# Quantised context product, MX feed-forward, grouped cross-attention, and second gated feed-forward

A Trainium2 kernel in raw Bass, and a series of changes to it. Each change is traced through the code, then its result is given.

The kernel runs hand-placed instruction streams on `sp`, `pe`, `act`, `pool` and `dve`, ordered against each other by counted semaphores. A first phase projects the context into keys and values that go to `k_scr` and `v_scr`, while weight chunks are block-scaled, rounded into `mx_q`, written to `mx_w`, transposed through PSUM bank 0 and kept in `WT`. Layer 0 adds a quantised context product and a feed-forward (`gate_up`, `turn_inter`, `down`) to `X`, with the last five key projections (`LATE_KEYS`) fitted into PSUM banks named by `LATE_BANK`. Layer 1 is cross-attention over 32 heads and 8 key groups: every engine runs `unit(U, u, g)` with static units at both ends and a `Fori` over `g` from 1 to 6, each unit mixing scores, probabilities, values, queries and output projection of different units. A second feed-forward accumulates over 11 slices.

## The inputs

The reference program's inputs, by name, type and shape:

~~~text
x: float32 [2, 256, 512]
ctx_4096: float32 [2, 512, 512]
mask_BxSxS2_ff0: float32 [2, 256, 512]
L0_xattn_x1_scale: float32 [1]
L0_xattn_x1_zp: float32 [1]
L0_xattn_x2_scale: float32 [1]
L0_xattn_x2_zp: float32 [1]
L0_ffn_w_gate: float32 [1376, 512]
L0_ffn_w_up: float32 [1376, 512]
L0_ffn_w_down: float32 [512, 1376]
L1_xattn_wq: float32 [512, 4096]
L1_xattn_wk: float32 [512, 1024]
L1_xattn_wv: float32 [512, 1024]
L1_xattn_wo: float32 [4096, 512]
L1_ffn_gate_w: float32 [1376, 512]
L1_ffn_up_w: float32 [1376, 512]
L1_ffn_down_w: float32 [512, 1376]
L1_ffn_gate_scale: float32 []
L1_ffn_up_scale: float32 []
L1_ffn_down_scale: float32 []
~~~

## The kernel

This version passes the check below. Parts that the changes do not touch are left out, as marked.

~~~python
from contextlib import ExitStack
import numpy as np
import concourse.bass as bass
from concourse import mybir
ALU = mybir.AluOpType
ACT = mybir.ActivationFunctionType
AX = mybir.AxisListType
F32 = mybir.dt.float32
F32R = mybir.dt.float32r
BF16 = mybir.dt.bfloat16
FP8 = mybir.dt.float8e4
U32 = mybir.dt.uint32
U16 = mybir.dt.uint16
I32 = mybir.dt.int32
P = 128
BATCH, SEQ, D, CTX = 2, 256, 512, 512
TOK = BATCH * SEQ
NT = TOK // P
KD = D // P
CTOK = BATCH * CTX
NCT = CTOK // P
NH, NKV, DH = 32, 8, 128
INTER = 1376
NI = -(-INTER // P)
IPAD = NI * P
BLK = 32
NMX = 3 * NI
MXT = 4
NFULL = NMX // MXT
NCH = NFULL + 1
CH = MXT * D
ROW_BANKS = ([4, 5, 0, 7], [4, 5, 6, 7])
STEPS = (
    ([("v", 0, 0), ("v", 1, 0), ("v", 2, 0), ("v", 3, 0)], [("k", 0, 1)]),
    ([("v", 0, 1), ("v", 1, 1)], [("k", 1, 0)]),
    ([("k", 1, 1), ("v", 2, 1)], [("k", 2, 0)]),
    ([("v", 3, 1), ("k", 2, 1)], [("v", 4, 0)]),
    ([("v", 4, 1), ("k", 3, 0)], [("k", 3, 1)]),
    ([("v", 5, 0), ("v", 5, 1)], [("k", 4, 0)]),
    ([("k", 4, 1), ("v", 6, 0)], [("v", 6, 1)]),
    ([("v", 7, 0), ("v", 7, 1)], [("k", 5, 0)]),
)
LATE_KEYS = ((5, 1), (6, 0), (6, 1), (7, 0), (7, 1))
LATE_BANK = (3, 6, 2, 1, 3)
VALUES = [unit[1:] for step in STEPS for part in step for unit in part if unit[0] == "v"]
KEYS_AT = {1: 2, 3: 3, 4: 4, 5: 5}
Q_AT, L0_AT = 1, 4
EXP_MASK = 0x7F800000
ROUND = 1.5 * 2.0 ** 23
LIFT = 2.0 ** 22
FLOOR = 1.5 * 2.0 ** 20
HALF = 2 * D
NSLOT = 4
NRAW = 3
ROTATE = (5, 6, 7)
LIFT_BANK = (1, 3)
NUNIT = NH * BATCH // 2
NTILE = 4
BIG = 3.0e38
class Tally:
    def __init__(self, sem):
        self.sem, self.n = sem, 0
    def mark(self, instruction):
        instruction.then_inc(self.sem, 1)
        self.n += 1
def after(eng, sem, value):
    if isinstance(value, int) and value <= 0:
        return
    eng.wait_ge(sem, value)
def first_keys(g):
    return isinstance(g, int) and g == 0
def within(index, count):
    return not isinstance(index, int) or 0 <= index < count
def build(nc, x, ctx_rows, ctx_cols, mask, scalars, ident, rope_k, rope_q, mxw, mxw_last,
          wk, wv, wq, wo, gate_w, up_w, down_w, k_scr, v_scr, out):
    with ExitStack() as ctx:
        def sem(name):
            return ctx.enter_context(nc.semaphore(name))
        def sb(name, shape, dt, scope=ctx):
            return scope.enter_context(nc.sbuf_tensor(name, shape, dt))
        ps = ctx.enter_context(nc.psum_tensor("ps", [P, 8 * 512], F32))
        psb = ps[:].bitcast(BF16)
        def bank(n, cols=512):
            return ps[:, n * 512:n * 512 + cols]
        def query_bank(head):
            return bank(7 if isinstance(head, int) and head == 1 else 6)
        def project_bank(V, i):
            return bank(6 if isinstance(V, int) and V == NUNIT - 1 and i == 1 else 7)
        def bank16(n, cols):
            return psb[:, n * 1024:n * 1024 + cols]
        X = sb("X", [P, NT, D], F32)
        ropeK = sb("ropeK", [P, 2, CTX], F32)
        xhat = sb("xhat", [P, NT, D], F32)
        idf = sb("idf", [P, P], F32)
# ... lines 95 to 103 left out
        with ExitStack() as a:
            ctxT = sb("ctxT", [P, KD, CTOK], F32, a)
            wk_sb = sb("wk_sb", [P, 2, KD, DH], F32, a)
            k_st = sb("k_st", [P, NSLOT, CTX], F32, a)
            wv_sb = sb("wv_sb", [P, KD, NKV * DH], F32, a)
            v_st = sb("v_st", [P, NSLOT, 512], F32, a)
            mx_raw = sb("mx_raw", [P, NRAW, CH], F32, a)
            mx_w = sb("mx_w", [P, 2, CH], BF16, a)
# ... lines 112 to 116 left out
            WT = sb("WT", [P, NMX, D], BF16, a)
# ... lines 118 to 232 left out
        def rotating(unit):
            return ROTATE[place[unit] % len(ROTATE)]
        def keys_out(i, b):
            n = 2 * i + b
            return (k_roped, n + 1) if i == 0 else (k_copied, n - 1)
# ... lines 238 to 248 left out
        def _(sp):
# ... lines 250 to 255 left out
            def k_load(i):
                after(sp, k_sums, 2 * (i - 1))
                sp.dma_start(wk_sb[:, i % 2], wk[i]).then_inc(wk_in[i % 2], 16)
            def key_store(i, b):
                slot = (2 * i + b) % NSLOT
                sp.wait_ge(*keys_out(i, b))
                sp.dma_start(k_scr[i, b], k_st[:, slot]).then_inc(k_stored[slot], 16)
            def value_store(i, n):
                seq = VALUES.index((i, n))
                sp.wait_ge(v_copied, seq + 1)
                sp.dma_start(v_scr[4 * n:4 * n + 4, :, i].rearrange("g p c -> p g c"),
                             v_st[:, seq % NSLOT].rearrange("p (g c) -> p g c", g=4)).then_inc(v_stored[seq % NSLOT], 16)
            def stores(units):
                for kind, i, j in units:
# ... lines 270 to 273 left out
            def ctxT_load(b):
                sp.dma_start(ctxT[:, :, b * CTX:(b + 1) * CTX], ctx_cols[:, b * CTX:(b + 1) * CTX].rearrange("(k p) c -> p k c", p=P)).then_inc(ctxT_in[b], 16)
            def wv_load(n):
                sp.dma_start(wv_sb[:, :, n * 512:(n + 1) * 512],
                             wv[:, n * 512:(n + 1) * 512].rearrange("(k p) c -> p k c", p=P)).then_inc(wv_in[n], 16)
# ... lines 279 to 285 left out
            mx_load(1)
            sp.dma_start(ropeK[:], rope_k).then_inc(rk_in, 16)
            ctxT_load(1)
            mx_load(2)
# ... lines 290 to 303 left out
            sp.wait_ge(mx_turned, 2 * NFULL + 1)
            for slot in range(NSLOT):
                sp.wait_ge(k_stored[slot], 16 * ((11 - slot + NSLOT - 1) // NSLOT))
                sp.wait_ge(v_stored[slot], 16 * 2 * NCT // NSLOT)
            def wq_load(h, par):
                if within(h, NH):
                    after(sp, wq_split, h - 1)
                    sp.dma_start(wq_raw[:, par], wq[bass.ds(h, 1)].rearrange("o p k c -> (o p) k c")).then_inc(wq_in[par], 16)
            def wo_load(h, par):
                if within(h, NH):
                    after(sp, wo_split, h - 1)
                    sp.dma_start(wo_raw[:, par], wo[bass.ds(h, 1)].rearrange("o p c -> (o p) c")).then_inc(wo_in[par], 16)
            def keys_load(g, b):
                if within(g, NKV):
                    after(sp, k_split, 2 * (g - 1) + b + 1)
                    rows = k_scr[bass.ds(g, 1), b].rearrange("o p c -> (o p) c")
                    sp.dma_start(kr[:, b], rows).then_inc(kr_in[b], 16)
                    if not first_keys(g):
                        sp.dma_start(kr_swp[0:64, b], rows[64:128]).then_inc(kr_in[b], 16)
                        sp.dma_start(kr_swp[64:128, b], rows[0:64]).then_inc(kr_in[b], 16)
            def values_load(g, b):
                if within(g, NKV):
                    after(sp, v_split, 2 * (g - 1) + b + 1)
                    sp.dma_start(vr[:, b], v_scr[bass.ds(g, 1), :, 4 * b:4 * b + 4].rearrange("o p t c -> (o p) t c")).then_inc(vr_in[b], 16)
            def unit(U, u, g):
                wq_load(U + 4, u % 2)
                wo_load(U, u % 2)
                if u == 1:
                    keys_load(g + 1, 0)
                if u == 2:
                    keys_load(g + 1, 1)
                    values_load(g + 1, 0)
                if u == 3:
                    values_load(g + 1, 1)
# ... lines 338 to 344 left out
            values_load(0, 1)
            wq_load(2, 0)
            wq_load(3, 1)
            k_load(7)
            for i, b in LATE_KEYS[:4]:
                key_store(i, b)
            sp.wait_ge(ffn0_done, NT)
            for U in range(4):
                unit(U, U, 0)
                if U == 0:
                    key_store(*LATE_KEYS[4])
            for slot in range(NSLOT):
                sp.wait_ge(k_stored[slot], 16 * 2 * NKV // NSLOT)
            with sp.Fori(1, NKV - 1) as g:
                for u in range(4):
                    unit(4 * g + u, u, g)
            for U in range(NUNIT - 4, NUNIT):
                unit(U, U % 4, NKV - 1)
            def ffn_load(c, p):
                if within(c, NI):
                    after(sp, fw_split, 2 * c - 2)
                    for m, w in enumerate((gate_w, up_w, down_w)):
                        sp.dma_start(ffn_raw[:, p, m], w[bass.ds(c, 1)].rearrange("o p c -> (o p) c")).then_inc(fw_in[p], 16)
            sp.wait_ge(ffn0_done, NT)
            for c in range(2):
# ... lines 370 to 380 left out
        def _(pe):
            mm = nc.tensor.matmul
            def take(unit):
# ... lines 384 to 386 left out
                return rotating(unit)
            def turn_quantised(turn):
                for h in range(2):
                    n = take(("q", turn, h))
                    for k in range(2):
                        for t in range(NT):
                            last = nc.tensor.transpose(bank16(n, HALF)[:, k * TOK + t * P:k * TOK + (t + 1) * P],
                                                       q1[:, t, (2 * h + k) * P:(2 * h + k + 1) * P], idb[:])
                    last.then_inc(q1_turned, 1)
            def attention0(b):
                pe.wait_ge(q2_ready, b + 1)
                n = take(("l", b, 0))
                for k in range(KD):
                    last = mm(bank(n), ones[:], q2[:, 4 * b + k], start=(k == 0), stop=(k == KD - 1))
                last.then_inc(l0_sums, 1)
                for t in range(2):
                    n = take(("l", b, t + 1))
                    for k in range(KD):
                        last = mm(bank(n), q1T[:, k, (2 * b + t) * P:(2 * b + t + 1) * P], q2[:, 4 * b + k], start=(k == 0), stop=(k == KD - 1))
                    last.then_inc(l0_sums, 1)
            def mx_turn(i, h):
                pe.wait_ge(mx_ready, i + 1)
                after(pe, mx_kept, 2 * i + h)
                for t in range(1 if i == NFULL else 2):
                    for k in range(KD):
                        lo = t * D + k * P
                        last = nc.tensor.transpose(bank16(0, HALF)[:, lo:lo + P],
                                                   mx_w[:, i % 2, h * HALF + lo:h * HALF + lo + P], idb[:])
                last.then_inc(mx_turned, 1)
            def key_part(i, b, n, parts):
                for k in parts:
                    last = mm(bank(n), wk_sb[:, i % 2, k], ctxT[:, k, b * CTX:(b + 1) * CTX], start=(k == 0), stop=(k == KD - 1))
                if parts[-1] == KD - 1:
                    last.then_inc(k_sums, 1)
# ... lines 421 to 433 left out
            def project_context(units):
                for kind, i, j in units:
                    n = take((kind, i, j))
                    if kind == "k":
                        keys(i, j, n)
                    else:
                        values(i, j, n)
            keys(0, 0, 0)
            for i in range(NFULL):
                project_context(STEPS[i][0])
                if i == 1:
                    pe.wait_ge(consts_ready, 2)
                    pe.wait_ge(k_roped, 1)
                if i > 0:
                    mx_turn(i - 1, 0)
                project_context(STEPS[i][1])
                if i > 0:
                    mx_turn(i - 1, 1)
                if i == Q_AT:
                    pe.wait_ge(q1_ready, NT)
                    turn_quantised(0)
                if i == L0_AT - 1:
                    pe.wait_ge(q1T_ready, 2)
                    attention0(0)
                if i == L0_AT:
                    attention0(1)
            pe.wait_ge(q1_ready, NT + 1)
            turn_quantised(1)
            pe.wait_ge(q1T_ready, 4)
            pe.wait_ge(mx_free, 2 * NFULL)
            pe.wait_ge(mx_kept, 12)
            slices = [(0, 4), (4, 8), (8, 11)]
            def gate_up(t):
                for c, (lo, hi) in enumerate(slices):
                    n = 3 * t + c
                    after(pe, inter_ready, n - 1)
                    w = (hi - lo) * P
                    for m in range(2):
                        for k in range(KD):
                            last = mm(bank(4 + 2 * (n % 2) + m, w).rearrange("p (t c) -> p t c", c=P), q1T[:, k, t * P:(t + 1) * P],
                                      WT[:, m * NI + lo:m * NI + hi, k * P:(k + 1) * P], start=(k == 0), stop=(k == KD - 1))
                    last.then_inc(gu_sums, 1)
            def turn_inter(t):
                pe.wait_ge(intq_ready, t + 1)
                after(pe, intT_ready, t)
                for c in range(NI):
                    last = nc.tensor.transpose(bank16(0, IPAD)[:, c * P:(c + 1) * P], int_q[:, t % 2, c * P:(c + 1) * P], idb[:])
                last.then_inc(intq_turned, 1)
            def late_keys(n, parts):
                i, b = LATE_KEYS[n]
                if parts[0] == 0:
                    pe.wait_ge(wk_in[i % 2], 16 * (i // 2 + 1))
                    if n == 1:
                        pe.wait_ge(inter_ready, 3 * NT)
                    if n == 2:
                        pe.wait_ge(ffn0_done, 3)
                    if n == 3:
                        pe.wait_ge(intT_ready, NT)
                    if n == 4:
                        pe.wait_ge(ffn0_done, 4)
                key_part(i, b, LATE_BANK[n], parts)
            def down(t):
                pe.wait_ge(intT_ready, t + 1)
                if t == 1:
                    pe.wait_ge(*keys_out(*LATE_KEYS[0]))
                after(pe, ffn0_done, t - 1)
                for c in range(NI):
                    last = mm(bank(2 + t % 2), int_T[:, t % 2, c * P:(c + 1) * P], WT[:, 2 * NI + c], start=(c == 0), stop=(c == NI - 1))
                last.then_inc(down_sums, 1)
            gate_up(0)
            late_keys(0, range(0, 2))
            mx_turn(NFULL - 1, 0)
            mx_turn(NFULL - 1, 1)
            gate_up(1)
            mx_turn(NFULL, 0)
            late_keys(0, range(2, 4))
            pe.wait_ge(mx_kept, 2 * NFULL + 1)
            turn_inter(0)
            for t in range(2, NT):
                gate_up(t)
                down(t - 2)
                turn_inter(t - 1)
            late_keys(1, range(0, 2))
            down(NT - 2)
# ... lines 518 to 531 left out
            def three(out_ap, left, right, first, final):
                mm(out_ap, left[0], right[0], start=first, stop=False)
                mm(out_ap, left[0], right[1], start=False, stop=False)
                return mm(out_ap, left[1], right[0], start=False, stop=final)
            turn_rows(2, ROW_BANKS[0])
            def score(U, u, j, g):
                if not within(U, NUNIT):
                    return
                b, n, pair, hh = u % 2, 4 * U + j, (u // 2) % 2, j // 2
# ... lines 541 to 544 left out
                after(pe, exps, n - 1)
                if isinstance(U, int) and n == 1:
                    pe.wait_ge(*keys_out(*LATE_KEYS[3]))
                cols = slice(b * SEQ + (j % 2) * P, b * SEQ + (j % 2) * P + P)
                three(bank(j % 2), [qt[:, pair, hh, s, cols] for s in range(2)], [kt[:, s, b] for s in range(2)],
                      True, True).then_inc(scores, 1)
            def turn_probs(U, u, j):
                V, v, i = (U, u, j - 3) if j == 3 else (U - 1, (u - 1) % 4, j + 1)
                if not within(V, NUNIT):
                    return
                n = 4 * V + i
                pe.wait_ge(probs, n + 1)
                after(pe, p_split, n - 1)
                if isinstance(V, int) and n < 2:
                    pe.wait_ge(*keys_out(*LATE_KEYS[2 + 2 * n]))
                for k in range(4):
                    last = nc.tensor.transpose(bank(2 + i % 2)[:, k * P:(k + 1) * P], prob[:, i, k * P:(k + 1) * P], idf[:])
                last.then_inc(p_turned, 1)
            def weigh(U, u, j, g):
                V, v, k = (U - 1, (u - 1) % 4, 0) if j == 3 else (U - 2, (u - 2) % 4, j + 1)
                if not within(V, NUNIT):
                    return
                b = v % 2
                if k == 0:
                    pe.wait_ge(p_split, 4 * V + 4)
                    after(pe, o_split, V - 1)
                    if v < 2:
# ... lines 572 to 575 left out
                    last.then_inc(pv_sums, 1)
            def query(U, u, j):
                H, par = U + 3, (u + 1) % 2
                if not within(H, NH) or j == 0:
                    return
                if j == 1:
                    pe.wait_ge(wq_split, H + 1)
                    first = isinstance(H, int) and H <= 2
                    after(pe, q_cosed, H // 2 if first else H)
                steps = [(k, l, r) for k in range(KD) for l, r in ((0, 0), (0, 1), (1, 0))]
                for n in range(4 * j - 4, 4 * j):
                    k, l, r = steps[n]
                    if isinstance(H, int) and H == 0 and n == 0:
                        pe.wait_ge(*keys_out(*LATE_KEYS[1]))
                    if isinstance(H, int) and H == 0 and (l, r) == (0, 0):
                        pe.wait_ge(xtl_ready, k + 1)
                    last = mm(query_bank(H), wq_sb[:, par, l, k], xt[:, r, k], start=(n == 0), stop=(n == 11))
                if j == 3:
                    last.then_inc(q_sums, 1)
            def project(U, u, j):
                V, v = U - 3, (u - 3) % 4
                if not within(V, NUNIT):
                    return
                i, hh, pair = j // 2, j % 2, (v // 2) % 2
                if j == 0:
                    pe.wait_ge(o_split, V + 1)
                    if v % 2 == 0:
                        pe.wait_ge(wo_split, V + 2)
                if hh == 0:
                    after(pe, proj_added, 2 * V)
                    if not isinstance(V, int) or V < NUNIT - 1:
                        after(pe, proj_added, 2 * V + i)
                last = three(project_bank(V, i), [oT[:, v % 2, s, hh * SEQ + i * P:hh * SEQ + (i + 1) * P] for s in range(2)],
# ... lines 609 to 611 left out
            def unit(U, u, g):
                for j in range(4):
                    if j % 2 == 1:
                        project(U, u, j)
                    score(U, u, j, g)
                    turn_probs(U, u, j)
                    weigh(U, u, j, g)
                    query(U, u, j)
                    if isinstance(U, int) and U in (-2, -1) and j == 3:
                        late_keys(4, range(2 * U + 4, 2 * U + 6))
                    if j % 2 == 0:
                        project(U, u, j)
            for U in range(-3, 4):
                unit(U, U % 4, U // 4)
            with pe.Fori(1, NKV - 1) as g:
                for u in range(4):
                    unit(4 * g + u, u, g)
# ... lines 629 to 632 left out
            def gate_up1(c, p):
                pe.wait_ge(fw_split, 2 * c + 1)
                after(pe, int1_ready, c - 1)
                for m, done in ((0, g1_sums), (1, u1_sums)):
                    for k in range(KD):
                        if isinstance(c, int) and c == 0 and m == 0:
                            pe.wait_ge(xtl_ready, KD + k + 1)
                        last = three(bank(2 * m + p), [fw[:, p, m, s, k * P:(k + 1) * P] for s in range(2)],
                                     [xt_again[:, s, k] for s in range(2)], k == 0, k == KD - 1)
                    last.then_inc(done, 1)
            def down1(c, p):
                pe.wait_ge(fw_split, 2 * c + 2)
                pe.wait_ge(int1_split, c + 1)
                for t in range(NT):
                    last = three(bank(4 + t), [int1s[:, p, s, t * P:(t + 1) * P] for s in range(2)],
                                 [fw[:, p, 2, s] for s in range(2)], isinstance(c, int) and c == 0, isinstance(c, int) and c == NI - 1)
                    last.then_inc(d1_sums, 1)
            gate_up1(0, 0)
# ... lines 651 to 661 left out
        def _(act):
            copy = nc.scalar.copy
            def keep_quantised(turn):
                for h in range(2):
                    act.wait_ge(q1_turned, 2 * turn + h + 1)
                    copy(q1T[:, 2 * h:2 * h + 2].rearrange("p k c -> p (k c)"), bank16(rotating(("q", turn, h)), HALF)).then_inc(q1T_ready, 1)
            def key_bank(i, b):
                if (i, b) in LATE_KEYS:
                    return LATE_BANK[LATE_KEYS.index((i, b))]
                return rotating(("k", i, b))
            def copy_keys(i, b):
                act.wait_ge(k_sums, 2 * i + b + 1)
                slot = (2 * i + b) % NSLOT
                after(act, k_stored[slot], 16 * (i // 2))
                copy(k_st[:, slot], bank(key_bank(i, b))).then_inc(k_copied, 1)
            def swap(b):
                act.wait_ge(k_sums, b + 1)
# ... lines 679 to 681 left out
            def copy_values(i, h):
                seq = VALUES.index((i, h))
                act.wait_ge(v_sums, seq + 1)
                slot = seq % NSLOT
                after(act, v_stored[slot], 16 * (seq // NSLOT))
                copy(v_st[:, slot], bank(rotating(("v", i, h)))).then_inc(v_copied, 1)
            def mx_keep(i, h):
                n = 1 if i == NFULL else 2
                act.wait_ge(mx_turned, 2 * i + h + 1)
                copy(WT[:, MXT * i + 2 * h:MXT * i + 2 * h + n].rearrange("p t c -> p (t c)"), bank16(0, n * D)).then_inc(mx_kept, 1)
# ... lines 692 to 704 left out
            def rows_keep():
                act.wait_ge(q1_clipped, 1)
                for t in range(NT):
                    nc.scalar.activation(q1[:, t], xhat[:, t], ACT.Identity, bias=sx[:, 7:8], accum_out=rs1[:, 0, t:t + 1]).then_inc(q1_ready, 1)
            def context_scale(b):
                rows = ctx_f[:, 4 * b:4 * b + 4].rearrange("p t d -> p (t d)")
# ... lines 711 to 715 left out
            def context_keep(b):
                act.wait_ge(q2_clipped, b + 1)
                nc.scalar.activation(q2[:, 4 * b:4 * b + 4].rearrange("p t d -> p (t d)"), ctx_f[:, 4 * b:4 * b + 4].rearrange("p t d -> p (t d)"),
                                     ACT.Identity, bias=sx[:, 7:8]).then_inc(q2_ready, 1)
# ... lines 720 to 764 left out
            def keep_inter(t):
                act.wait_ge(intq_turned, t + 1)
                after(act, down_sums, t - 1)
                copy(int_T[:, t % 2], bank16(0, IPAD)).then_inc(intT_ready, 1)
            silu(0)
            mx_keep(NFULL - 1, 0)
# ... lines 771 to 781 left out
            def rows_high(turn, dst):
                for k in range(KD):
                    act.wait_ge(xh_turned, 4 * turn + k + 1)
                    copy(dst[:, 0, k], bank(ROW_BANKS[turn][k])).then_inc(xth_ready, 1)
            act.wait_ge(kr_in[0], 16)
            copy(kt[:, 0, 0], kr[:, 0]).then_inc(kh_ready, 1)
            act.wait_ge(kr_in[1], 16)
            copy(kt[:, 0, 1], kr[:, 1]).then_inc(kh_ready, 1)
            nc.scalar.activation(rsum[:, 0:1], sc[:, 0:1], ACT.Exp, scale=0.0)
            rows_high(0, xt)
# ... lines 792 to 810 left out
            def unit(U, u, g):
                for j in range(4):
                    if j == 0 and within(U + 2, NH):
                        H = U + 2
                        act.wait_ge(q_sums, H + 1)
                        after(act, q_roped, H)
                        copy(q_swp[0:64], query_bank(H)[64:128])
                        copy(q_swp[64:128], query_bank(H)[0:64]).then_inc(q_swapped, 1)
                        if isinstance(U, int) and U == 0:
                            copy_keys(*LATE_KEYS[4])
                    if j == 3 and within(U - 2, NUNIT):
                        V = U - 2
                        act.wait_ge(pv_sums, V + 1)
                        after(act, proj_sums, 2 * V - 2)
                        copy(oT[:, u % 2, 0], bank(4 + u % 2)).then_inc(oh_ready, 1)
                    probs_high(U, u, j)
                    exponent(U, u, j)
                    if j == 2 and within(U + 2, NH):
                        H, par = U + 2, (u + 2) % 4
                        act.wait_ge(q_roped, H + 1)
                        after(act, scores, 4 * U - 4 if u % 2 == 0 else 4 * U)
                        copy(qt[:, par // 2, par % 2, 0], q_cos[:]).then_inc(qh_ready, 1)
                    if j == 1 and u == 3 and not first_keys(g + 1) and within(g + 1, NKV):
                        act.wait_ge(key_roped, 2 * g + 1)
                        after(act, scores, 4 * U)
                        copy(kt[:, 0, 0], kr[:, 0]).then_inc(kh_ready, 1)
                    if j == 1 and u == 0 and not first_keys(g) and within(g, NKV):
                        act.wait_ge(key_roped, 2 * g)
                        after(act, scores, 4 * U)
                        copy(kt[:, 0, 1], kr[:, 1]).then_inc(kh_ready, 1)
                    if j == 3 and u < 2 and within(g, NKV):
                        act.wait_ge(vr_in[u], 16 * (g + 1))
                        after(act, pv_sums, U - 1)
                        copy(vt[:, 0, u], vr[:, u]).then_inc(vh_ready, 1)
            for U in range(-3, 4):
                unit(U, U % 4, U // 4)
            with act.Fori(1, NKV - 1) as g:
                for u in range(4):
                    unit(4 * g + u, u, g)
            for U in range(NUNIT - 4, NUNIT + 3):
                unit(U, U % 4, U // 4)
            def silu_slice(c, p):
                act.wait_ge(g1_sums, c + 1)
                after(act, int1_ready, c - 1)
                nc.scalar.activation(silu1[:, p], bank(p), ACT.Silu, scale=sc[:, 4:5]).then_inc(silu1_ready, 1)
            def inter_high(c, p):
                act.wait_ge(int1_ready, c + 1)
                after(act, u1_sums, c + 1)
                copy(int1s[:, p, 0], int1[:, p]).then_inc(int1h_ready, 1)
# ... lines 860 to 868 left out
        def _(pool):
# ... lines 870 to 873 left out
            def width(i):
                return D if i == NFULL else CH
            def scale_in(i):
                pool.wait_ge(mx_scale, i + 1)
                n, p = width(i), i % NRAW
                tt(blocks(mx_raw[:, p, 0:n]), blocks(mx_raw[:, p, 0:n]), over(mx_r[:, p, 0:n // BLK], n // BLK), ALU.mult).then_inc(mx_scaled, 1)
            def scale_out(i):
                pool.wait_ge(mx_rounded, i + 1)
                after(pool, mx_turned, 2 * (i - 1))
                n, p, e = width(i), i % 2, i % NRAW
                tt(blocks(mx_w[:, p, 0:n]), blocks(mx_q[:, p, 0:n]), over(mx_e[:, e, 0:n // BLK], n // BLK), ALU.mult).then_inc(mx_ready, 1)
            def fp6_out(dst, n, turn, done):
                pool.wait_ge(f6_clipped, turn + 1)
                tt(blocks(dst), blocks(f6c[:, 0:n]), over(f6_e[:, 0:n // BLK], n // BLK), ALU.mult).then_inc(done, 1)
            def key_sine(b):
                pool.wait_ge(k_swapped, b + 1)
                tt(k_swp[:, b], k_swp[:, b], ropeK[:, 1], ALU.mult).then_inc(k_sined, 1)
            scale_in(0)
            pool.wait_ge(rk_in, 16)
            key_sine(0)
            scale_in(1)
            for i in range(NFULL):
# ... lines 896 to 900 left out
                if i == L0_AT + 2:
                    fp6_out(q1[:].rearrange("p t d -> p (t d)"), NT * D, 0, q1_ready)
            scale_out(NFULL)
            for t in range(NT):
# ... lines 905 to 911 left out
            def unit(U, u, g):
                for j in range(4):
                    V, v, i = (U, u, j - 1) if j else (U - 1, (u - 1) % 4, 3)
                    if within(V, NUNIT):
                        pool.wait_ge(inverse, 4 * V + i + 1)
                        pool.sem_inc(pool_past_wait, 1)
                        nc.gpsimd.tensor_scalar(prob[:, i], prob[:, i], rinv[:, i:i + 1], 1.0, ALU.mult, ALU.mult).then_inc(probs, 1)
                    if j == 0 and within(U + 2, NH):
                        pool.wait_ge(q_swapped, U + 3)
                        tt(q_swp[:].rearrange("p (b c) -> p b c", b=BATCH), q_swp[:].rearrange("p (b c) -> p b c", b=BATCH),
                           ropeQ[:, 1].unsqueeze(1).to_broadcast([P, BATCH, SEQ]), ALU.mult).then_inc(q_sined, 1)
                    if j == 1 and within(U + 4, NH):
                        H, par = U + 4, u
                        load = g * 2 + (u + 4) // 2 + 1
                        pool.wait_ge(wq_in[par % 2], 16 * load)
                        after(pool, q_sums, H - 1)
                        split(wq_sb[:, par % 2, 0], wq_sb[:, par % 2, 1], wq_raw[:, par % 2], wqh_ready, wq_split, H + 1)
                    if j == 3 and u in (1, 2) and within(g + 1, NKV) and not first_keys(g + 1):
                        b = u - 1
                        pool.wait_ge(kr_in[b], 48 * g + 64)
                        tt(kr[:, b], kr[:, b], ropeK[:, 0], ALU.mult).then_inc(key_cosed, 1)
                        tt(kr_swp[:, b], kr_swp[:, b], ropeK[:, 1], ALU.mult).then_inc(key_sined, 1)
                    if j == 2 and within(U - 1, NH):
                        H, par = U - 1, (u - 1) % 4
                        load = g * 2 + (u + 3) // 2 - 1
                        pool.wait_ge(wo_in[par % 2], 16 * load)
                        if isinstance(H, int) and H == 0:
                            pool.wait_ge(k_sums, 2 * NKV)
                        if u % 2 == 1:
                            after(pool, proj_sums, 2 * U - 6)
                        split(wo_sb[:, par // 2, par % 2, 0], wo_sb[:, par // 2, par % 2, 1], wo_raw[:, par % 2], woh_ready, wo_split, H + 1)
            pool.wait_ge(wq_in[0], 16)
            split(wq_sb[:, 0, 0], wq_sb[:, 0, 1], wq_raw[:, 0], wqh_ready, wq_split, 1)
            pool.wait_ge(rq_in, 16)
            for U in range(-3, 4):
                unit(U, U % 4, U // 4)
            with pool.Fori(1, NKV - 1) as g:
                for u in range(4):
                    unit(4 * g + u, u, g)
# ... lines 951 to 979 left out
        def _(dve):
# ... lines 981 to 984 left out
            def chain(tally, instruction):
                tally.mark(instruction)
                dve.wait_ge(tally.sem, tally.n)
            def row_stats(t):
                ln.mark(nc.vector.bn_stats(stats[:, t], X[:, t]))
            def aggregate(lo, hi):
                dve.wait_ge(ln_step, ln.n)
                for t in range(lo, hi):
                    ln.mark(nc.vector.bn_aggr(meanvar[:, t], stats[:, t]))
            def normalise(lo, hi):
                aggregate(lo, hi)
                standardise(lo, hi)
# ... lines 997 to 1007 left out
            def layernorm():
                for t in range(NT):
                    row_stats(t)
                normalise(0, NT)
            def rows(ap):
                return ap.rearrange("p t d -> p (t d)")
# ... lines 1014 to 1025 left out
            def clip_rows():
                dve.wait_ge(q1_rounded, 1)
                ts(rows(xhat[:]), rows(xhat[:]), ROUND, ROUND + 255.0, ALU.max, ALU.min).then_inc(q1_clipped, 1)
# ... lines 1029 to 1032 left out
            def sum_rows():
                dve.wait_ge(q1_ready, NT)
                chain(quant, ts(rs1[:, 1], rs1[:, 0], sx[:, 3:4], None, ALU.mult))
            def attention0(b):
                dve.wait_ge(l0_sums, 3 * b + 1)
                ts(col[:], bank(rotating(("l", b, 0))), sx[:, 5:6], sx[:, 2:3], ALU.add, ALU.mult).then_inc(l0_read, 1)
                dve.wait_ge(l0_read, 3 * b + 1)
                for t in range(2):
                    dve.wait_ge(l0_sums, 3 * b + t + 2)
                    stt(xhat[:, 2 * b + t], bank(rotating(("l", b, t + 1))), rs1[:, 1, 2 * b + t:2 * b + t + 1], col[:], ALU.add, ALU.add).then_inc(l0_read, 1)
                dve.wait_ge(l0_read, 3 * b + 3)
                for t in range(2 * b, 2 * b + 2):
                    stt(X[:, t], xhat[:, t], sx[:, 4:5], X[:, t], ALU.mult, ALU.add).then_inc(l0_done, 1)
            def width(i):
                return D if i == NFULL else CH
# ... lines 1048 to 1051 left out
            def mx_exponents(i):
                p, m = i % NRAW, width(i) // BLK
                after(dve, mx_ready, i - NRAW + 1)
                dve.wait_ge(mxa_step, 2 * i + 1)
                ts(mx_e[:, p, 0:m].bitcast(U32), mx_amax[:, 0:m].bitcast(U32), EXP_MASK, 0x80000000, ALU.bitwise_and, ALU.bitwise_or).then_inc(mxa_step, 1)
                dve.wait_ge(mxa_step, 2 * i + 2)
                ts(mx_r[:, p, 0:m].bitcast(I32), mx_e[:, p, 0:m].bitcast(I32), -1.0, -(2.0 ** 24), ALU.mult, ALU.add).then_inc(mx_scale, 1)
            def mx_round(i, h):
                p, n = i % 2, D if i == NFULL else HALF
                v = mx_raw[:, i % NRAW, h * HALF:h * HALF + n]
                lo = LIFT_BANK[h] * 1024
                lifted = psb[:, lo:lo + 2 * n].rearrange("p (n h) -> p n h", h=2)[:, :, 1]
                dve.wait_ge(mx_lifted, 2 * i + h + 1)
                stt(v, lifted, FLOOR, v, ALU.max, ALU.add).then_inc(mx_added, 1)
                dve.wait_ge(mx_added, 2 * i + h + 1)
                after(dve, mx_ready, i - 1)
                stt(mx_q[:, p, h * HALF:h * HALF + n], lifted, FLOOR, v, ALU.max, ALU.subtract).then_inc(mx_free, 1)
            def mx_clip(i):
                p, n = i % 2, width(i)
                dve.wait_ge(mx_free, 2 * i + (1 if i == NFULL else 2))
                ts(mx_q[:, p, 0:n], mx_q[:, p, 0:n], 1.5, -1.5, ALU.min, ALU.max).then_inc(mx_rounded, 1)
            def key_cosine(b):
                n = 0 if b == 0 else rotating(("k", 0, b))
                dve.wait_ge(rk_in, 16)
                dve.wait_ge(k_swapped, b + 1)
                tt(bank(n), bank(n), ropeK[:, 0], ALU.mult).then_inc(k_cosed, 1)
            def key_rotate(b):
                n = 0 if b == 0 else rotating(("k", 0, b))
                dve.wait_ge(k_cosed, b + 1)
                dve.wait_ge(k_sined, b + 1)
                tt(k_st[:, b], bank(n), k_swp[:, b], ALU.add).then_inc(k_roped, 1)
            def fp6(src, n):
                m = n // BLK
# ... lines 1085 to 1133 left out
            def inter_products(t):
                for c, (lo, hi) in enumerate(bounds):
                    n = 3 * t + c
                    dve.wait_ge(silu_ready, n + 1)
                    tt(int0[:, lo:hi], silu0[:, n % 2, 0:hi - lo], bank(5 + 2 * (n % 2), hi - lo), ALU.mult).then_inc(inter_ready, 1)
            def inter_quantise(t):
                dve.wait_ge(inter_ready, 3 * t + 3)
                fp6(int0[:], IPAD)
                fp6_clip(IPAD, [(q1_ready, NT + 1), (intq_ready, t)])
            def add_down(t):
                dve.wait_ge(down_sums, t + 1)
                tt(X[:, t], bank(2 + t % 2), X[:, t], ALU.add).then_inc(ffn0_done, 1)
# ... lines 1146 to 1167 left out
            for b in range(BATCH):
                dve.wait_ge(kh_ready, b + 1)
                tt(kt[:, 1, b], kr[:, b], kt[:, 0, b].bitcast(F32), ALU.subtract).then_inc(k_split, 1)
            dve.wait_ge(mask_in, 16)
            def unit(U, u, g):
                for j in range(4):
                    if j % 2 == 1 and within(U - 3, NUNIT):
# ... lines 1175 to 1177 left out
                        tt(X[:, tile], project_bank(V, i), X[:, tile], ALU.add).then_inc(proj_added, 1)
                        if isinstance(U, int) and U == NUNIT + 2 and i == 0:
                            dve.wait_ge(proj_added, 2 * NUNIT - 1)
                            row_stats(2)
                            aggregate(2, 3)
                    if j == 3 and within(U - 2, NUNIT):
                        dve.wait_ge(oh_ready, U - 1)
                        tt(oT[:, u % 2, 1], bank(4 + u % 2), oT[:, u % 2, 0].bitcast(F32), ALU.subtract).then_inc(o_split, 1)
                        if isinstance(U, int) and U == NUNIT + 1:
                            dve.wait_ge(proj_added, 2 * NUNIT - 2)
                            row_stats(0)
# ... lines 1189 to 1201 left out
                    if j == 0 and within(U + 2, NH):
                        H = U + 2
                        if isinstance(U, int) and H == 0:
                            dve.wait_ge(rq_in, 16)
                        dve.wait_ge(q_swapped, H + 1)
# ... lines 1207 to 1214 left out
                    if j == 1 and within(U + 2, NH):
                        dve.wait_ge(q_sined, U + 3)
                        dve.wait_ge(q_cosed, U + 3)
                        tt(q_cos[:], q_cos[:], q_swp[:], ALU.add).then_inc(q_roped, 1)
                    if j == 2 and within(U + 2, NH):
                        par = (u + 2) % 4
                        dve.wait_ge(qh_ready, U + 3)
                        tt(qt[:, par // 2, par % 2, 1], q_cos[:], qt[:, par // 2, par % 2, 0].bitcast(F32), ALU.subtract).then_inc(q_split, 1)
                    if j == 2 and u in (3, 0) and not first_keys(g + 1 if u == 3 else g) and within(g + 1 if u == 3 else g, NKV):
                        b = 0 if u == 3 else 1
                        dve.wait_ge(kh_ready, 2 * (g + 1) + 1 if u == 3 else 2 * g + 2)
                        tt(kt[:, 1, b], kr[:, b], kt[:, 0, b].bitcast(F32), ALU.subtract).then_inc(k_split, 1)
                    if (u, j) in ((2, 2), (3, 0)) and within(g + 1, NKV) and not first_keys(g + 1):
                        b = u - 2
                        dve.wait_ge(key_cosed, 2 * g + b + 1)
                        dve.wait_ge(key_sined, 2 * g + b + 1)
                        tt(kr[:, b], kr[:, b], kr_swp[:, b], ALU.add).then_inc(key_roped, 1)
                    if j == 0 and u in (1, 2) and within(g, NKV):
                        b = u - 1
                        dve.wait_ge(vh_ready, 2 * g + b + 1)
                        tt(vt[:, 1, b], vr[:, b], vt[:, 0, b].bitcast(F32), ALU.subtract).then_inc(v_split, 1)
            for U in range(-3, 4):
                unit(U, U % 4, U // 4)
            with dve.Fori(1, NKV - 1) as g:
                for u in range(4):
                    unit(4 * g + u, u, g)
# ... lines 1241 to 1266 left out
def kernel(x, ctx_4096, mask_BxSxS2_ff0, L0_xattn_x1_scale, L0_xattn_x1_zp, L0_xattn_x2_scale, L0_xattn_x2_zp,
# ... lines 1268 to 1272 left out
    def pad(w, rows):
        return np.concatenate([w, np.zeros((rows - w.shape[0], w.shape[1]), w.dtype)])
    def slices(w):
        k, n = w.shape
        return w.reshape(k // P, P, n // P, P).transpose(2, 1, 0, 3)
# ... lines 1278 to 1307 left out
    args = [nc.dram_tensor(k, v.shape, mybir.dt.from_np(v.dtype), kind="ExternalInput").ap() for k, v in arrays.items()]
    k_scr = nc.dram_tensor("k_scr", (NKV, BATCH, P, CTX), F32, kind="Internal").ap()
    v_scr = nc.dram_tensor("v_scr", (NKV, P, NCT, DH), F32, kind="Internal").ap()
    out = nc.dram_tensor("out", (TOK, D), F32, kind="ExternalOutput").ap()
# ... lines 1312 to 1315 left out
~~~

## The check

Each version is built for the chip and then run in the instruction-level simulator with its race detector on. The run must end, and the outputs must be finite and agree with the reference within bounds. A version can fail by a data race (a PSUM bank conflict among them), a semaphore race, a deadlock, NaN or inf, wrong values, a read of memory that it has not written, or a refusal by the build. The simulator fills memory that was never written with NaN and refuses most reads of bytes that still belong to an earlier tile.

## Change 1, to the kernel above

~~~diff
--- before.py
+++ after.py
@@ -41,7 +41,7 @@
     ([("v", 7, 0), ("v", 7, 1)], [("k", 5, 0)]),
 )
 LATE_KEYS = ((5, 1), (6, 0), (6, 1), (7, 0), (7, 1))
-LATE_BANK = (3, 6, 2, 1, 3)
+LATE_BANK = (3, 1, 1, 2, 3)
 VALUES = [unit[1:] for step in STEPS for part in step for unit in part if unit[0] == "v"]
 KEYS_AT = {1: 2, 3: 3, 4: 4, 5: 5}
 Q_AT, L0_AT = 1, 4
@@ -929,7 +929,6 @@
                     if j == 3 and u in (1, 2) and within(g + 1, NKV) and not first_keys(g + 1):
                         b = u - 1
                         pool.wait_ge(kr_in[b], 48 * g + 64)
-                        tt(kr[:, b], kr[:, b], ropeK[:, 0], ALU.mult).then_inc(key_cosed, 1)
                         tt(kr_swp[:, b], kr_swp[:, b], ropeK[:, 1], ALU.mult).then_inc(key_sined, 1)
                     if j == 2 and within(U - 1, NH):
                         H, par = U - 1, (u - 1) % 4
@@ -1224,6 +1223,10 @@
                         b = 0 if u == 3 else 1
                         dve.wait_ge(kh_ready, 2 * (g + 1) + 1 if u == 3 else 2 * g + 2)
                         tt(kt[:, 1, b], kr[:, b], kt[:, 0, b].bitcast(F32), ALU.subtract).then_inc(k_split, 1)
+                    if (u, j) in ((1, 2), (2, 3)) and within(g + 1, NKV) and not first_keys(g + 1):
+                        b = u - 1
+                        dve.wait_ge(kr_in[b], 48 * g + 64)
+                        tt(kr[:, b], kr[:, b], ropeK[:, 0], ALU.mult).then_inc(key_cosed, 1)
                     if (u, j) in ((2, 2), (3, 0)) and within(g + 1, NKV) and not first_keys(g + 1):
                         b = u - 2
                         dve.wait_ge(key_cosed, 2 * g + b + 1)
~~~

The change assigns three entries of `LATE_BANK` to other banks, and moves the cosine multiply of `kr` from `pool` to `dve`. Two things are to be checked: whether late keys (7, 0) enter bank 2 only after `add_down(2)` has read it, and whether late keys (6, 1) enter bank 1 only after `copy_keys(6, 0)` has read the sums there.

`down(2)` writes bank 2, and `add_down(2)` reads it and raises `ffn0_done` to 3. Beside `wk_in`, keys (7, 0) await `intT_ready` 4, but keys (6, 1) await `ffn0_done` 3, and `copy_keys` numbers the sums of (6, 1) and (7, 0) 14 and 15, the order in which `pe` ends them.

Keys (6, 0) and (6, 1) now share bank 1. Entry 2 awaits `ffn0_done` 3, raised by `dve`, while the read in `copy_keys(6, 0)` is marked by `k_copied` 11. Entry 2 does not ask for that count, but entry 1 uses bank 1 sooner.

`turn_inter(2)` writes `bank16(0, IPAD)`: 1408 bf16 are 2816 bytes, so slices 8 to 10 lie in bank 1. `keep_inter(2)` on `act` reads them once `intq_turned` is 3 and `down_sums` is 1. On `pe`, `late_keys(1, range(0, 2))` follows `turn_inter(2)` directly and awaits `inter_ready` 12, the products of `gate_up(3)`, which was issued before `turn_inter(2)`. No wait there asks for `intT_ready` 3. The first matmul can therefore write bank 1 against that read, which the Trainium skill's page "PSUM — Partial Sum Buffer" calls a collision, and slices 8 to 10 can be lost.

Verdict: it fails with a data race.

Result: the version failed with a data race.

~~~text
PsumBankConflict: PSUM bank conflict (core 0): Activation READ(ps) and the earlier PE WRITE(ps) both use PSUM bank 1, partitions 0-31, and nothing orders them: the earlier instruction is PE instruction #452 and engine Activation is only synchronized with PE instructions through #451. Two engines may not access one 2048-byte PSUM bank within the same 32-partition quadrant at the same time, reads included and whether or not their bytes overlap (here partitions 0-127 on PE and 0-127 on Activation): the bank is one single-ported RAM per partition and the hardware does not arbitrate. On trn2 the NEFF runs to completion and NRT reports TRAINIUM_NC_ERROR_TYPE_PSUM_COLLISION (NRT_EXEC_COMPLETED_WITH_ERR, code 1004), a colliding read can return corrupted data and a colliding Activation or DVE write is mostly dropped; measured for every pairing of a PE write, an Activation read or write and a DVE read or write in one block, clean across quadrants and across banks. Order the two with a semaphore wait, or put them on different banks. (neuron-cc's scheduler fences such pairs, in a pass concourse does not run; Tile serializes the accesses to each PSUM bank.)
[cut]
~~~

## Change 2, to the kernel above

This one passes the check and is taken as given; a later change starts from it.

~~~diff
--- before.py
+++ after.py
@@ -585,8 +585,6 @@
                 steps = [(k, l, r) for k in range(KD) for l, r in ((0, 0), (0, 1), (1, 0))]
                 for n in range(4 * j - 4, 4 * j):
                     k, l, r = steps[n]
-                    if isinstance(H, int) and H == 0 and n == 0:
-                        pe.wait_ge(*keys_out(*LATE_KEYS[1]))
                     if isinstance(H, int) and H == 0 and (l, r) == (0, 0):
                         pe.wait_ge(xtl_ready, k + 1)
                     last = mm(query_bank(H), wq_sb[:, par, l, k], xt[:, r, k], start=(n == 0), stop=(n == 11))
@@ -929,7 +927,6 @@
                     if j == 3 and u in (1, 2) and within(g + 1, NKV) and not first_keys(g + 1):
                         b = u - 1
                         pool.wait_ge(kr_in[b], 48 * g + 64)
-                        tt(kr[:, b], kr[:, b], ropeK[:, 0], ALU.mult).then_inc(key_cosed, 1)
                         tt(kr_swp[:, b], kr_swp[:, b], ropeK[:, 1], ALU.mult).then_inc(key_sined, 1)
                     if j == 2 and within(U - 1, NH):
                         H, par = U - 1, (u - 1) % 4
@@ -1224,6 +1221,10 @@
                         b = 0 if u == 3 else 1
                         dve.wait_ge(kh_ready, 2 * (g + 1) + 1 if u == 3 else 2 * g + 2)
                         tt(kt[:, 1, b], kr[:, b], kt[:, 0, b].bitcast(F32), ALU.subtract).then_inc(k_split, 1)
+                    if (u, j) in ((1, 2), (2, 3)) and within(g + 1, NKV) and not first_keys(g + 1):
+                        b = u - 1
+                        dve.wait_ge(kr_in[b], 48 * g + 64)
+                        tt(kr[:, b], kr[:, b], ropeK[:, 0], ALU.mult).then_inc(key_cosed, 1)
                     if (u, j) in ((2, 2), (3, 0)) and within(g + 1, NKV) and not first_keys(g + 1):
                         b = u - 2
                         dve.wait_ge(key_cosed, 2 * g + b + 1)
~~~

## Change 3, on top of change 2

~~~diff
--- before.py
+++ after.py
@@ -585,6 +585,8 @@
                 steps = [(k, l, r) for k in range(KD) for l, r in ((0, 0), (0, 1), (1, 0))]
                 for n in range(4 * j - 4, 4 * j):
                     k, l, r = steps[n]
+                    if isinstance(H, int) and H == 0 and n == 0:
+                        pe.wait_ge(*keys_out(*LATE_KEYS[1]))
                     if isinstance(H, int) and H == 0 and (l, r) == (0, 0):
                         pe.wait_ge(xtl_ready, k + 1)
                     last = mm(query_bank(H), wq_sb[:, par, l, k], xt[:, r, k], start=(n == 0), stop=(n == 11))
~~~

The change puts a `keys_out(*LATE_KEYS[1])` wait before head 0's first matmul in `query`, and leaves the cosine multiply of `kr` on `dve`. Two things are to be checked: whether the `k_copied` count awaited covers the read of bank 6 and is reached without later `pe` work, and whether the multiply of `kr[:, b]` follows its load and precedes the add that signals `key_roped`.

For key (6, 0), `keys_out` has `n = 12` and gives `(k_copied, 11)`. `copy_keys` adds one per key from (1, 0) on, so (6, 0) is number 11, and it reads `LATE_BANK[1]`, bank 6, the bank `query_bank(0)` returns. That copy needs `k_sums` 13 and `k_stored[0]` 48. Sum 13 belongs to `late_keys(1, ...)`, begun before `down(NT - 2)`; inside `unit`, the `late_keys` call is entry 4, sum 16. The 48 comes from stores of keys 0, 4 and 8. `query` is now, line for line, that of the kernel above, which passes with this wait.

`keys_load` gives `kr_in[b]` 16 for group 0 and 48 for each later group, so group `g + 1` is complete at `48 * g + 64`, the count `dve` awaits before multiplying `kr[:, b]`. The multiplies at (1, 2) and (2, 3) raise `key_cosed` to `2 * g + 1` and `2 * g + 2`. The adds at (2, 2) and (3, 0) await exactly those counts, then raise `key_roped`. The next load of `kr[:, b]` waits for `k_split` of this group.

Verdict: it passes the check.

Result: the version passed the check.

## Change 4, on top of change 3

~~~diff
--- before.py
+++ after.py
@@ -556,7 +556,7 @@
                 pe.wait_ge(probs, n + 1)
                 after(pe, p_split, n - 1)
                 if isinstance(V, int) and n < 2:
-                    pe.wait_ge(*keys_out(*LATE_KEYS[2 + 2 * n]))
+                    pe.wait_ge(*keys_out(*LATE_KEYS[3 + n]))
                 for k in range(4):
                     last = nc.tensor.transpose(bank(2 + i % 2)[:, k * P:(k + 1) * P], prob[:, i, k * P:(k + 1) * P], idf[:])
                 last.then_inc(p_turned, 1)
~~~

The change makes the first two sets of transposes in `turn_probs` wait for `LATE_KEYS[3]` and `LATE_KEYS[4]`, where they waited for `LATE_KEYS[2]` and `LATE_KEYS[4]`. Two things are to be checked: whether the `k_copied` count awaited for `n == 0` covers the read of keys (6, 1) from bank 2, and whether that count is reached without any `pe` work that comes after the wait.

`LATE_BANK` puts keys (6, 1) in bank 2, and `keys_out(6, 1)` is `(k_copied, 12)`. For `n == 0` the transposes go to `bank(2 + i % 2)` with `i = 0`, also bank 2. `LATE_KEYS[3 + n]` is (7, 0), whose `keys_out` has 14 - 1, so the wait is for `k_copied` 13. A count of 13 includes 12, so this wait cannot pass where one for (6, 1) would still block. For `n == 1`, `3 + n` and `2 + 2 * n` are both 4: keys (7, 1), count 14, guarding bank 3 with the same line.

The case `n == 0` has `V = 0` and `i = j - 3 = 0`, so it is `turn_probs(0, 0, 3)`. In the same `unit`, `pe` has already run `score(0, 0, 1, 0)`. There `n = 4 * U + j` is 1, and that branch executes `pe.wait_ge(*keys_out(*LATE_KEYS[3]))`, the very same count of 13. `pe` cannot come to `j == 3` without having passed it, so the new wait is met on arrival and depends on no transpose or matmul behind it.

Verdict: it passes the check.

Result: the version passed the check.
